# Tidy-up of host-side helpers and one buffer alias in the four-layer GNN kernel

A Trainium2 kernel in raw Bass, reviewed for correctness before it was run.

## The reference

~~~python
import numpy as np
import jax
import jax.numpy as jnp
def _softmax(x, axis=-1):
    return jax.nn.softmax(x, axis=axis)
def _gelu(x):
    return jax.nn.gelu(x, approximate=True)
def _silu(x):
    return jax.nn.silu(x)
def _sigmoid(x):
    return jax.nn.sigmoid(x)
def _layernorm(x, axis=-1, eps=1e-05):
    m = jnp.mean(x, axis=axis, keepdims=True)
    v = jnp.var(x, axis=axis, keepdims=True)
    return (x - m) / jnp.sqrt(v + eps)
def _scatter_add(tgt, idx, src, axis=0):
    return tgt.at[idx].add(src)
def _segment_sum(src, seg, n):
    return jax.ops.segment_sum(src, seg, n)
kernel_name = 'mk_gnn_preln_d4_gnn_r16_d1814d'
def setup_inputs(seed: int=0):
    np.random.seed(seed)
    _w = jnp.asarray
    def _rec_inputs():
        import jax
        import jax.numpy as jnp
        _gk = jax.random.key(seed)
        x = -2.574e-06 + 0.06228 * jax.random.normal(jax.random.fold_in(_gk, 1), (6250, 256), jnp.float32)
        _s = jax.random.randint(jax.random.fold_in(_gk, 2), (50000,), 0, 6250, jnp.int32)
        _d = jax.random.randint(jax.random.fold_in(_gk, 3), (50000,), 0, 6250, jnp.int32)
        _loop = jnp.arange(6250, dtype=jnp.int32)
        src = jnp.concatenate([_s, _d, _loop])
        dst = jnp.concatenate([_d, _s, _loop])
        _o = jnp.argsort(dst, stable=True)
        src = src[_o]
        dst = dst[_o]
        edge_weight = jax.random.uniform(jax.random.fold_in(_gk, 13), (106250,), jnp.float32, 0.0, 0.999998)
        return (x, src, dst, edge_weight)
    x, src, dst, edge_weight = _rec_inputs()
    def _L0_gnn_setup():
        import jax, jax.numpy as jnp
        import numpy as np
        MIN_NORM = 1e-15
        BALL_EPS = 1e-05
        C = 1.0
        N_NODES, N_EDGES, D_IN, D_OUT = (2500, 20000, 256, 256)
        def _sqnorm(x):
            return jnp.sum(x * x, axis=-1, keepdims=True)
        def _norm(x):
            return jnp.maximum(jnp.sqrt(_sqnorm(x)), MIN_NORM)
        def _artanh(x):
            return jnp.arctanh(jnp.clip(x, -1.0 + 1e-07, 1.0 - 1e-07))
        def _lam(x, c):
            return jnp.maximum(2.0 / jnp.maximum(1.0 - c * _sqnorm(x), MIN_NORM), MIN_NORM)
        def mobius_add(x, y, c):
            x2, y2 = (_sqnorm(x), _sqnorm(y))
            xy = jnp.sum(x * y, axis=-1, keepdims=True)
            num = (1.0 + 2.0 * c * xy + c * y2) * x + (1.0 - c * x2) * y
            den = 1.0 + 2.0 * c * xy + c * c * x2 * y2
            return num / jnp.maximum(den, MIN_NORM)
        def expmap0(u, c):
            sc = jnp.sqrt(c)
            un = _norm(u)
            return jnp.tanh(sc * un) * u / (sc * un)
        def logmap0(p, c):
            sc = jnp.sqrt(c)
            pn = _norm(p)
            return _artanh(sc * pn) * p / (sc * pn)
        def expmap(u, base, c):
            sc = jnp.sqrt(c)
            un = _norm(u)
            second = jnp.tanh(sc * _lam(base, c) * un / 2.0) * u / (sc * un)
            return mobius_add(base, second, c)
        def logmap(p, base, c):
            sub = mobius_add(-base, p, c)
            sn = _norm(sub)
            sc = jnp.sqrt(c)
            return 2.0 / (sc * _lam(base, c)) * _artanh(sc * sn) * sub / sn
        def mobius_matvec(W, x, c):
            sc = jnp.sqrt(c)
            xn = _norm(x)
            mx = x @ W.T
            mxn = _norm(mx)
            res = jnp.tanh(mxn / xn * _artanh(sc * xn)) * mx / (mxn * sc)
            is_zero = jnp.all(mx == 0.0, axis=-1, keepdims=True)
            return jnp.where(is_zero, jnp.zeros_like(res), res)
        def project(x, c):
            n = _norm(x)
            maxn = (1.0 - BALL_EPS) / jnp.sqrt(c)
            return jnp.where(n > maxn, x / n * maxn, x)
        key = jax.random.key(seed)
        k1, k2, k3, k4, k5 = jax.random.split(key, 5)
        x_tan = 0.2 * jax.random.normal(k1, (N_NODES, D_IN), jnp.float32)
        x = project(expmap0(x_tan, C), C)
        bound = 0.05 * float(np.sqrt(6.0 / (D_IN + D_OUT)))
        weight = jax.random.uniform(k2, (D_OUT, D_IN), jnp.float32, -bound, bound)
        bias = 0.01 * jax.random.normal(k3, (D_OUT,), jnp.float32)
        edge_index = jax.random.randint(k4, (2, N_EDGES), 0, N_NODES, dtype=jnp.int32)
        edge_weight = jax.random.uniform(k5, (N_EDGES,), jnp.float32)
        return {'x': x, 'weight': weight, 'bias': bias, 'edge_index': edge_index, 'edge_weight': edge_weight}
    _L0_gnn_all = _L0_gnn_setup()
    _L0_gnn_in = {k: v for k, v in _L0_gnn_all.items() if k in ('weight', 'bias')}
    del _L0_gnn_all
    def _L1_gnn_setup():
        import jax, jax.numpy as jnp
        import numpy as np
        N_NODES = 625
        N_EDGES = 20000
        D_IN = 256
        D_OUT = 256
        MAX_NORM = 0.95
        def _expmap0(u):
            un = jnp.linalg.norm(u, axis=-1, keepdims=True)
            un_c = jnp.maximum(un, 1e-15)
            return jnp.tanh(un_c) * u / un_c
        key = jax.random.key(seed)
        ks = jax.random.split(key, 7)
        x = jax.random.normal(ks[0], (N_NODES, D_IN), dtype=jnp.float32)
        edge_index = jax.random.randint(ks[1], (2, N_EDGES), 0, N_NODES, dtype=jnp.int64)
        W = jax.random.normal(ks[2], (D_OUT, D_IN), dtype=jnp.float32) * (1.0 / np.sqrt(D_IN))
        b = jax.random.normal(ks[3], (D_OUT,), dtype=jnp.float32) * 0.02
        mag_w = jax.random.normal(ks[4], (1, D_IN), dtype=jnp.float32) * 0.02
        mag_b = jax.random.normal(ks[5], (1,), dtype=jnp.float32) * 0.02
        attn_w = jax.random.normal(ks[6], (1, 2 * D_OUT), dtype=jnp.float32) * (1.0 / np.sqrt(2 * D_OUT))
        return {'x': x, 'edge_index': edge_index, 'W': W, 'b': b, 'mag_w': mag_w, 'mag_b': mag_b, 'attn_w': attn_w}
    _L1_gnn_all = _L1_gnn_setup()
    _L1_gnn_in = {k: v for k, v in _L1_gnn_all.items() if k in ('W', 'b', 'mag_w', 'mag_b', 'attn_w')}
    del _L1_gnn_all
    def _L2_gnn_setup():
        import jax, jax.numpy as jnp
        import numpy as np
        N_NODES = 6250
        N_EDGES = 200000
        D_IN = 256
        D_OUT = 256
        ALPHA = 0.2
        key = jax.random.key(seed)
        k1, k2, k3, k4 = jax.random.split(key, 4)
        inp = jax.random.normal(k1, (N_NODES, D_IN), dtype=jnp.float32)
        edge = jax.random.randint(k2, (2, N_EDGES), 0, N_NODES, dtype=jnp.int64)
        W = jax.random.normal(k3, (D_IN, D_OUT), dtype=jnp.float32) * (1.414 * np.sqrt(2.0 / (D_IN + D_OUT)))
        a = jax.random.normal(k4, (1, 2 * D_OUT), dtype=jnp.float32) * (1.414 * np.sqrt(2.0 / (1 + 2 * D_OUT)))
        return {'input': inp, 'edge': edge, 'W': W, 'a': a}
    _L2_gnn_all = _L2_gnn_setup()
    _L2_gnn_in = {k: v for k, v in _L2_gnn_all.items() if k in ('W', 'a')}
    del _L2_gnn_all
    def _L3_gnn_setup():
        import jax, jax.numpy as jnp
        import numpy as np
        N_NODES = 6250
        N_EDGES = 100000
        D_IN = 256
        D_OUT = 256
        key = jax.random.key(seed)
        k1, k2, k3, k4, k5 = jax.random.split(key, 5)
        feat = jax.random.normal(k1, (N_NODES, D_IN), dtype=jnp.float32)
        src = jax.random.randint(k2, (N_EDGES,), 0, N_NODES, dtype=jnp.int32)
        dst = jax.random.randint(k3, (N_EDGES,), 0, N_NODES, dtype=jnp.int32)
        gain = float(np.sqrt(2.0))
        limit = gain * float(np.sqrt(6.0 / (D_IN + D_OUT)))
        w_neigh = jax.random.uniform(k4, (D_OUT, D_IN), minval=-limit, maxval=limit, dtype=jnp.float32)
        w_self = jax.random.uniform(k5, (D_OUT, D_IN), minval=-limit, maxval=limit, dtype=jnp.float32)
        b_self = jnp.zeros((D_OUT,), dtype=jnp.float32)
        return {'feat': feat, 'src': src, 'dst': dst, 'w_neigh': w_neigh, 'w_self': w_self, 'b_self': b_self}
    _L3_gnn_all = _L3_gnn_setup()
    _L3_gnn_in = {k: v for k, v in _L3_gnn_all.items() if k in ('w_neigh', 'w_self', 'b_self')}
    del _L3_gnn_all
    return {'x': x, 'src': src, 'dst': dst, 'edge_weight': edge_weight, 'L0_gnn_weight': _L0_gnn_in['weight'], 'L0_gnn_bias': _L0_gnn_in['bias'], 'L1_gnn_W': _L1_gnn_in['W'], 'L1_gnn_b': _L1_gnn_in['b'], 'L1_gnn_mag_w': _L1_gnn_in['mag_w'], 'L1_gnn_mag_b': _L1_gnn_in['mag_b'], 'L1_gnn_attn_w': _L1_gnn_in['attn_w'], 'L2_gnn_W': _L2_gnn_in['W'], 'L2_gnn_a': _L2_gnn_in['a'], 'L3_gnn_w_neigh': _L3_gnn_in['w_neigh'], 'L3_gnn_w_self': _L3_gnn_in['w_self'], 'L3_gnn_b_self': _L3_gnn_in['b_self']}
def reference(x, src, dst, edge_weight, L0_gnn_weight, L0_gnn_bias, L1_gnn_W, L1_gnn_b, L1_gnn_mag_w, L1_gnn_mag_b, L1_gnn_attn_w, L2_gnn_W, L2_gnn_a, L3_gnn_w_neigh, L3_gnn_w_self, L3_gnn_b_self):
    import jax
    import jax.numpy as jnp
    def _L0_gnn_ref(x, weight, bias, edge_index, edge_weight):
        import jax, jax.numpy as jnp
        import numpy as np
        MIN_NORM = 1e-15
        BALL_EPS = 1e-05
        C = 1.0
        N_NODES, N_EDGES, D_IN, D_OUT = (2500, 20000, 256, 256)
        def _sqnorm(x):
            return jnp.sum(x * x, axis=-1, keepdims=True)
        def _norm(x):
            return jnp.maximum(jnp.sqrt(_sqnorm(x)), MIN_NORM)
        def _artanh(x):
            return jnp.arctanh(jnp.clip(x, -1.0 + 1e-07, 1.0 - 1e-07))
        def _lam(x, c):
            return jnp.maximum(2.0 / jnp.maximum(1.0 - c * _sqnorm(x), MIN_NORM), MIN_NORM)
        def mobius_add(x, y, c):
            x2, y2 = (_sqnorm(x), _sqnorm(y))
            xy = jnp.sum(x * y, axis=-1, keepdims=True)
            num = (1.0 + 2.0 * c * xy + c * y2) * x + (1.0 - c * x2) * y
            den = 1.0 + 2.0 * c * xy + c * c * x2 * y2
            return num / jnp.maximum(den, MIN_NORM)
        def expmap0(u, c):
            sc = jnp.sqrt(c)
            un = _norm(u)
            return jnp.tanh(sc * un) * u / (sc * un)
        def logmap0(p, c):
            sc = jnp.sqrt(c)
            pn = _norm(p)
            return _artanh(sc * pn) * p / (sc * pn)
        def expmap(u, base, c):
            sc = jnp.sqrt(c)
            un = _norm(u)
            second = jnp.tanh(sc * _lam(base, c) * un / 2.0) * u / (sc * un)
            return mobius_add(base, second, c)
        def logmap(p, base, c):
            sub = mobius_add(-base, p, c)
            sn = _norm(sub)
            sc = jnp.sqrt(c)
            return 2.0 / (sc * _lam(base, c)) * _artanh(sc * sn) * sub / sn
        def mobius_matvec(W, x, c):
            sc = jnp.sqrt(c)
            xn = _norm(x)
            mx = x @ W.T
            mxn = _norm(mx)
            res = jnp.tanh(mxn / xn * _artanh(sc * xn)) * mx / (mxn * sc)
            is_zero = jnp.all(mx == 0.0, axis=-1, keepdims=True)
            return jnp.where(is_zero, jnp.zeros_like(res), res)
        def project(x, c):
            n = _norm(x)
            maxn = (1.0 - BALL_EPS) / jnp.sqrt(c)
            return jnp.where(n > maxn, x / n * maxn, x)
        c = jnp.float32(C)
        N = x.shape[0]
        src, dst = (edge_index[0], edge_index[1])
        x_src = x[src]
        x_dst = x[dst]
        msg = logmap(x_src, x_dst, c)
        msg = msg * edge_weight[:, None]
        agg = jax.ops.segment_sum(msg, dst, num_segments=N)
        u = expmap(agg, x, c)
        h = mobius_matvec(weight, u, c)
        b_ball = expmap0(jnp.broadcast_to(bias, h.shape), c)
        h = mobius_add(h, b_ball, c)
        h_tan = jax.nn.relu(logmap0(h, c))
        h = expmap0(h_tan, c)
        return project(h, c)
    def _L1_gnn_ref(x, edge_index, W, b, mag_w, mag_b, attn_w):
        import jax, jax.numpy as jnp
        import numpy as np
        N_NODES = 625
        N_EDGES = 20000
        D_IN = 256
        D_OUT = 256
        MAX_NORM = 0.95
        def _expmap0(u):
            un = jnp.linalg.norm(u, axis=-1, keepdims=True)
            un_c = jnp.maximum(un, 1e-15)
            return jnp.tanh(un_c) * u / un_c
        N = x.shape[0]
        F_out = W.shape[0]
        h_raw = x @ W.T + b
        h_dir = h_raw / jnp.maximum(jnp.linalg.norm(h_raw, axis=-1, keepdims=True), 1e-12)
        h_mag = jax.nn.sigmoid(x @ mag_w.T + mag_b) * 1.5
        h = h_dir * h_mag
        src, tgt = (edge_index[0], edge_index[1])
        h_src = h[src]
        h_tgt = h[tgt]
        a_s, a_t = (attn_w[0, :F_out], attn_w[0, F_out:])
        scores = h_src @ a_s + h_tgt @ a_t
        mx = jnp.maximum(jax.ops.segment_max(scores, tgt, num_segments=N), -1000000000.0)
        ex = jnp.exp(scores - mx[tgt])
        se = jax.ops.segment_sum(ex, tgt, num_segments=N)
        attn_weights = ex / (se[tgt] + 1e-10)
        agg = jax.ops.segment_sum(h_src * attn_weights[:, None], tgt, num_segments=N)
        h_combined = h + agg
        h_poincare = _expmap0(h_combined)
        norms = jnp.linalg.norm(h_poincare, axis=1, keepdims=True)
        return jnp.where(norms > MAX_NORM, h_poincare * (MAX_NORM / (norms + 1e-08)), h_poincare)
    def _L2_gnn_ref(input, edge, W, a):
        import jax, jax.numpy as jnp
        import numpy as np
        N_NODES = 6250
        N_EDGES = 200000
        D_IN = 256
        D_OUT = 256
        ALPHA = 0.2
        N = input.shape[0]
        F_out = W.shape[1]
        src, dst = (edge[0], edge[1])
        h = input @ W
        a1, a2 = (a[0, :F_out], a[0, F_out:])
        score_src = h @ a1
        score_dst = h @ a2
        edge_e = jnp.exp(-jax.nn.leaky_relu(score_src[src] + score_dst[dst], negative_slope=ALPHA))
        e_rowsum = jax.ops.segment_sum(edge_e, src, num_segments=N)
        h_prime = jax.ops.segment_sum(edge_e[:, None] * h[dst], src, num_segments=N)
        h_prime = h_prime / e_rowsum[:, None]
        return jax.nn.elu(h_prime)
    def _L3_gnn_ref(feat, src, dst, w_neigh, w_self, b_self):
        import jax, jax.numpy as jnp
        import numpy as np
        N_NODES = 6250
        N_EDGES = 100000
        D_IN = 256
        D_OUT = 256
        n = feat.shape[0]
        summed = jax.ops.segment_sum(feat[src], dst, num_segments=n)
        deg = jax.ops.segment_sum(jnp.ones_like(dst, dtype=feat.dtype), dst, num_segments=n)
        h_neigh_raw = summed / jnp.maximum(deg, 1.0)[:, None]
        h_neigh = h_neigh_raw @ w_neigh.T
        rst = feat @ w_self.T + b_self + h_neigh
        return rst
    edge_index = jnp.stack([src, dst])
    h = jnp.maximum(_layernorm(x, axis=-1), 0.0)
    x = x + _L0_gnn_ref(h, L0_gnn_weight, L0_gnn_bias, edge_index, edge_weight)
    h = jnp.maximum(_layernorm(x, axis=-1), 0.0)
    x = x + _L1_gnn_ref(h, edge_index, L1_gnn_W, L1_gnn_b, L1_gnn_mag_w, L1_gnn_mag_b, L1_gnn_attn_w)
    h = jnp.maximum(_layernorm(x, axis=-1), 0.0)
    x = x + _L2_gnn_ref(h, edge_index, L2_gnn_W, L2_gnn_a)
    h = jnp.maximum(_layernorm(x, axis=-1), 0.0)
    x = x + _L3_gnn_ref(h, src, dst, L3_gnn_w_neigh, L3_gnn_w_self, L3_gnn_b_self)
    return x
_drawn_inputs = setup_inputs
def setup_inputs(seed=0):
    import zlib
    import numpy as np
    out = dict(_drawn_inputs(seed))
    spreads = {'L3_gnn_b_self': (0.0, 0.1)}
    factors = {'L1_gnn_mag_w': 4.215, 'L1_gnn_attn_w': 27.442, 'L1_gnn_b': 2.707}
    for name, (base, spread) in spreads.items():
        noise = np.random.default_rng([zlib.crc32(name.encode()), seed]).standard_normal(out[name].shape)
        drawn = base * np.exp(spread * noise) if base else spread * noise
        out[name] = jnp.asarray(drawn.astype(out[name].dtype))
    for name, factor in factors.items():
        out[name] = (out[name] * factor).astype(out[name].dtype)
    return out
~~~

## The kernel before

This version passed the check below.

Parts that the change does not touch are left out, as marked.

~~~python
from contextlib import ExitStack
import concourse.bass as bass
from concourse import mybir
P = 128
F32 = mybir.dt.float32
BF16 = mybir.dt.bfloat16
I32 = mybir.dt.int32
ALU = mybir.AluOpType
ACT = mybir.ActivationFunctionType
AX = mybir.AxisListType
N, D, E = 6250, 256, 106250
NB = -(-N // P)
TAIL = N - (NB - 1) * P
ET = -(-E // P)
EC = -(-ET // P)
W = D + 2
AUX, AUX2 = D, D + 1
RING = 16
HALF = RING // 2
S_REAL = ET + NB - 1
ITERS = -(-S_REAL // RING)
S = ITERS * RING
assert S - S_REAL <= 1
SH = S // 2
UN = 7
IX_EACH = 2 * (ITERS + 1)
assert ITERS % 2 == 1
assert NB % UN == 0 and SH <= 512 and TAIL > 96
OUTER = NB // UN
ACC_BANKS = 4
KEEP = 8
LAST_BIT = 6
LAST = 1 << LAST_BIT
assert NB <= LAST
AGG_BASE = (0, 2 * S, 3 * S, 4 * S)
FAR = 1 << 20
MIN_NORM, LN_EPS = 1e-15, 1e-5
CLIP = 0.99999988079071044921875
MAX_BALL = 1.0 - 1e-5
NO_SCORE = 1e30
def gnn_program(nc, x, src, dst, edge_weight, w0, bias0, w1, b1, mag_w, mag_b, attn_w, w2, a2,
                w_neigh, w_self, b_self, out):
    with ExitStack() as ctx:
        def sb(name, shape, dt=F32):
            return ctx.enter_context(nc.sbuf_tensor(name, shape, dt))
        sems = {}
        def sem(name):
            if name not in sems:
                sems[name] = ctx.enter_context(nc.semaphore(name))
            return sems[name]
        X = sb("X", [P, NB, D])
        H = sb("H", [P, NB, W])
        A = sb("A", [P, NB, W])
        G = sb("G", [P, RING, W])
        onehot = sb("onehot", [P, RING, P])
        plain = sb("plain", [P, RING, P], BF16)
        src_tab = sb("src_tab", [P, S + RING], I32)
        dst_tab = sb("dst_tab", [P, S])
        w_tab = sb("w_tab", [P, S])
        misc = sb("misc", [P, S])
        b_tab = misc[0:1, 0:S].bitcast(I32)
        same_tab = sb("same_tab", [P, S])
        bias_row = {"b1": misc[32:33, 0:D], "bs": misc[32:33, D:2 * D]}
        ones_row = misc[32:33, 2 * D:2 * D + P]
        u_sb = misc[64:64 + NB, 0:P]
        max_rows = misc[64:64 + NB, P:2 * P]
        t_rows = misc[64:64 + NB, 2 * P:3 * P]
        ix = sb("ix", [P, 2 * RING], I32)
        iota_node = sb("iota_node", [P, P])
        iota_part = sb("iota_part", [P, 1])
        ident = sb("ident", [P, P])
        wT = {n: sb(n, [P, 2, D]) for n in ("w0T", "w1T", "w2T", "wnT", "wsT")}
        zero_col = sb("zero_col", [P, 1])
        wide_rows = sb("wide_rows", [P, 4, D])
        wide = {n: wide_rows[:, j, :] for j, n in enumerate(("mag", "at_s", "at_t", "bb"))}
        wide["a_src"], wide["a_dst"] = wide["mag"], wide["at_s"]
        mag_b_col = sb("mag_b_col", [P, 1])
        vT = onehot[:, :, :].rearrange("p k e -> p (k e)")[:, 0:UN * D].rearrange("p (k d) -> p k d", k=UN)
        junk = G[:, 0:UN, 0:D]
        staged = junk
        stats = G[:, UN:, :].rearrange("p k w -> p (k w)")[:, 0:NB * 6].rearrange("p (b c) -> p b c", b=NB)
        mv = sb("mv", [P, NB, 2])
        cols = sb("cols", [P, 36, NB])
        ecols = sb("ecols", [P, 18, RING])
        zs = sb("zs", [P, RING])
        coef = sb("coef", [P, RING])
        x_flat = X[:, :, :].rearrange("p b d -> p (b d)")
        g2 = x_flat[:, 0:RING * W].rearrange("p (k w) -> p k w", k=RING)
        o = RING * W
        reset_tab = w_tab[:, :]
        oht = x_flat[:, o:o + RING * P].rearrange("p (k e) -> p k e", k=RING)
        o += RING * P
        plain2 = x_flat[:, o:o + RING * P // 2].bitcast(BF16).rearrange("p (k e) -> p k e", k=RING)
        o += RING * P // 2
        junk0 = x_flat[:, o:o + 2 * D].rearrange("p (k d) -> p k d", k=2)
        o += 2 * D
        assert o <= NB * D
        g_of, plain_of = (G, g2), (plain, plain2)
        ident_b = sb("ident_b", [P, P], BF16)
        sring = sb("sring", [P, RING])
        sring_max = sb("sring_max", [P, KEEP])
        sel_tab = w_tab[64:64 + NB, :]
        sel = sring[64:64 + NB, :]
        tiny = sb("tiny", [P, 8])
        table = nc.dram_tensor("table", [NB * P, W], F32, kind="Internal").ap()
        sel_dram = nc.dram_tensor("sel_dram", [NB, S], F32, kind="Internal").ap()
        max_dram = nc.dram_tensor("max_dram", [NB, P], F32, kind="Internal").ap()
        sums_dram = nc.dram_tensor("sums_dram", [NB, P, W], F32, kind="Internal").ap()
        psum = ctx.enter_context(nc.psum_tensor("psum", [P, 8, 512], F32))
        hot_bank = [psum[:, 6 + h, :].bitcast(BF16).rearrange("p (k e) -> p k e", k=HALF) for h in range(2)]
        turned = [psum[:, k % 4, 0:D] for k in range(UN)]
        product = [psum[:, 4 + k % 4, 0:D] for k in range(UN)]
        ncol = {}
        def col(name):
            if name not in ncol:
                ncol[name] = len(ncol)
                assert len(ncol) <= 36
            return cols[:, ncol[name], :]
        def colb(name, b):
            c = col(name)
            return c[:, bass.ds(b, 1)]
        a_flat = A[:, :, :].rearrange("p b w -> p (b w)")
        h_flat = H[:, :, :].rearrange("p b w -> p (b w)")
        running = a_flat[:, 0:KEEP * W].rearrange("p (k w) -> p k w", k=KEEP)
        own_left = a_flat[:, KEEP * W:KEEP * W + RING * P].rearrange("p (k e) -> p k e", k=RING)
        pick = a_flat[:, 0:EC * S].rearrange("p (c s) -> p c s", c=EC)
        iota_s = a_flat[:, EC * S:EC * S + S]
        sel_first = pick[64:64 + NB, EC // 2 + 1, :]
        o = 0
        rows_i, rows_f = {}, {}
        for name in ("dst", "src"):
            rows_i[name] = h_flat[:, o:o + EC * P].bitcast(I32).rearrange("p (c e) -> p c e", c=EC)
            rows_f[name] = h_flat[:, o + EC * P:o + 2 * EC * P].rearrange("p (c e) -> p c e", c=EC)
            o += 2 * EC * P
        rows_f["w"] = h_flat[:, o:o + EC * P].rearrange("p (c e) -> p c e", c=EC)
        o += EC * P
        tval = h_flat[:, o:o + EC * P].rearrange("p (c e) -> p c e", c=EC)
        o += EC * P
        tno_i = h_flat[:, o:o + EC].bitcast(I32)
        tno = h_flat[:, o + 8:o + 8 + EC]
        prev_i = h_flat[:, o + 16:o + 16 + EC].bitcast(I32)
        prev_b = h_flat[:, o + 24:o + 24 + EC].bitcast(I32)
        last_b = h_flat[:, o + 32:o + 32 + EC].bitcast(I32)
        t_start = h_flat[:, o + 40:o + 40 + EC]
        t_end = h_flat[:, o + 48:o + 48 + EC]
        iota_i = h_flat[:, o + 64:o + 64 + S].bitcast(I32)
        o += 64 + S
        wraw = h_flat[:, o:o + 4 * 2 * D].rearrange("p (n c d) -> p n c d", n=4, c=2)
        assert o + 8 * D <= NB * W and EC * S + S <= NB * W
        FULL = (ET - 1) // P
        WHOLE = ET - 1 - FULL * P
        REST = E - (ET - 1) * P
        def block_of(eng, v):
            return nc.s_assert_within(eng.snap(v & (LAST - 1)), 0, NB - 1,
                                      skip_runtime_bounds_check_because="set-up clamps the steps' blocks to NB - 1")
        block = ctx.enter_context(nc.Block())
        def sweep(eng, chain, step, then=None):
            with eng.Fori(0, OUTER) as i:
                for k in range(UN):
                    ins = step(i * UN + k, k)
                ins.then_inc(chain.sem, 1)
            chain.n += OUTER
            eng.wait_ge(chain.sem, chain.n)
        class Chain:
            def __init__(self, eng, name):
                self.eng, self.sem, self.n, self.turn, self.each = eng, sem(name), 0, None, 0
            def __call__(self, ins):
                ins.then_inc(self.sem, 1)
                self.n += 1
                self.eng.wait_ge(self.sem, self.n if self.turn is None else self.turn * self.each + self.n)
            def loop_begin(self, i, each):
                self.turn, self.each, self.first = i, each, self.n
            def loop_end(self, turns):
                assert self.n - self.first == self.each, self.n - self.first
                self.n = self.first + turns * self.each
                self.turn = None
        def landed(eng, i, base, shift, k):
            if base:
                eng.wait_ge(sem(f"gathered{k}"), i * 16 + 16 * (ITERS // 2 + 1 + (base // S - 1) * ITERS + 1 + shift // RING))
            else:
                eng.wait_ge(sem(f"gathered{k + shift % (2 * RING)}"), i * 16 + 16 * (shift // (2 * RING) + 1))
        def blk(t, b, lo=0, hi=D):
            return t[:, bass.ds(b, 1), lo:hi].rearrange("p b d -> p (b d)")
        @block.sync
        def _(sp):
            def rows_in(name, dram, t):
                sp.dma_start(t[:, 0:FULL, :], dram[0:FULL * P * P].rearrange("(c p e) -> p c e", c=FULL, p=P)).then_inc(sem("edges_in"), 16)
                sp.dma_start(t[0:WHOLE, FULL, :], dram[FULL * P * P:(ET - 1) * P].rearrange("(p e) -> p e", e=P)).then_inc(sem("edges_in"), 16)
                sp.dma_start(t[WHOLE:WHOLE + 1, FULL, 0:REST], dram[(ET - 1) * P:E].rearrange("(p e) -> p e", p=1)).then_inc(sem("edges_in"), 16)
            sp.wait_ge(sem("edges_padded"), 6)
            rows_in("dst", dst, rows_i["dst"])
            rows_in("src", src, rows_i["src"])
            rows_in("w", edge_weight, rows_f["w"])
            last_of = dst[P - 1:P - 1 + (ET - 2) * P + 1:P]
            with nc.allow_non_contiguous_dma(reason="one number of each tile"):
                sp.dma_start(prev_i[1:P, 0:1], last_of[0:P - 1].rearrange("(p c) -> p c", c=1)).then_inc(sem("edges_in"), 16)
                for c in range(1, EC):
                    n = min(P, ET - c * P)
                    sp.dma_start(prev_i[0:n, c:c + 1], last_of[c * P - 1:c * P - 1 + n].rearrange("(p c) -> p c", c=1)).then_inc(sem("edges_in"), 16)
            for n, w in enumerate((w0, w1, w_neigh, w_self)):
                sp.dma_start(wraw[:, n], w.rearrange("(c p) d -> p c d", p=P)).then_inc(sem("weights_in"), 16)
            sp.dma_start(wT["w2T"][:, :, :], w2.rearrange("(c p) d -> p c d", p=P)).then_inc(sem("weights_in"), 16)
            sp.dma_start(bias_row["b1"], b1.rearrange("(p d) -> p d", p=1)).then_inc(sem("weights_in"), 16)
            sp.dma_start(bias_row["bs"], b_self.rearrange("(p d) -> p d", p=1)).then_inc(sem("weights_in"), 16)
            sp.dma_start(wide["bb"], bias0.rearrange("(p d) -> p d", p=1).to_broadcast([P, D])).then_inc(sem("weights_in"), 16)
            for name, row in (("mag", mag_w), ("at_s", attn_w[:, 0:D]), ("at_t", attn_w[:, D:2 * D])):
                sp.dma_start(wide[name], row.to_broadcast([P, D])).then_inc(sem("vectors_in"), 16)
# ... lines 208 to 217 left out
            def store_sum(i, v, k, dram, ring, name, first):
                out_ = dram[bass.ds(block_of(sp, v), 1)]
                sp.wait_ge(sem(name), i * RING + (first + k + 1))
                sp.sem_inc(sem("sp_go"), 1)
                if ring is running:
                    sp.dma_start(out_.rearrange("o p w -> (o p) w"), ring[:, k % KEEP, :],
                                 cond=v >> LAST_BIT).then_inc(sem(f"stored{k % KEEP}"), 16)
                else:
                    sp.dma_start(out_.rearrange("o (p c) -> (o p) c", c=1), ring[:, k % KEEP:k % KEEP + 1],
                                 cond=v >> LAST_BIT).then_inc(sem(f"stored{k % KEEP}"), 16)
            def all_stored(passed):
# ... lines 229 to 440 left out
        def _(act):
            chain = Chain(act, "act_step")
            def func(out_, in_, f, **kw):
                kw.setdefault("bias", zero_col[:, 0:1])
                return act.activation(out_, in_, f, **kw)
            act.sem_inc(sem("turned_kept"), UN)
            act.sem_inc(sem("hot_kept"), 2)
# ... lines 448 to 506 left out
            def square_sums(source, name, go, n, done):
                act.wait_ge(sem(go), n)
                with act.Fori(0, OUTER) as i:
                    for k in range(UN):
                        b = i * UN + k
                        if k == 0:
                            act.wait_ge(sem("sq_turn"), sq[0] * OUTER + i + 1)
                        ins = func(vT[:, k, :], blk(source, b), ACT.Square, accum_out=colb(name, b))
                    ins.then_inc(sem("sq_turn"), 1)
                sq[0] += 1
                act.wait_ge(sem("sq_turn"), sq[0] * OUTER + 1)
                act.sem_inc(sem(done), 1)
            sq = [0]
            act.sem_inc(sem("sq_turn"), 1)
            rstd(0)
# ... lines 522 to 556 left out
            group_layer0(0, ITERS - 1, True)
            def node_func(n, out_, in_, f, **kw):
                act.wait_ge(sem("arg_ready"), n)
                func(out_, in_, f, **kw).then_inc(sem("value_ready"), 1)
            def node_logs(n, c):
                act.wait_ge(sem("arg_ready"), n)
                func(col("ln_p"), col(c), ACT.Ln, bias=tiny[:, 1:2])
                func(col("ln_m"), col(c), ACT.Ln, bias=tiny[:, 1:2], scale=-1.0).then_inc(sem("value_ready"), 1)
            square_sums(A, "aa", "sq_go", 1, "sq_done")
            node_func(1, col("f0"), col("f0"), ACT.Sqrt)
            node_func(2, col("f0"), col("f0"), ACT.Tanh)
            square_sums(A, "vv", "sq_go", 2, "sq_done")
            keep_turned(0)
            square_sums(A, "mm", "sq_go", 3, "sq_done")
            node_func(3, tiny[:, 3:4], tiny[:, 2:3], ACT.Sqrt)
            node_func(4, tiny[:, 4:5], tiny[:, 3:4], ACT.Tanh)
# ... lines 573 to 575 left out
            node_func(8, col("f3"), col("f3"), ACT.Tanh)
            square_sums(A, "aa", "sq_go", 4, "sq_done")
            node_func(9, col("f0"), col("f0"), ACT.Sqrt)
            node_logs(10, "f1")
            act.wait_ge(sem("log_ready"), 1)
            with act.Fori(0, OUTER) as i:
# ... lines 582 to 584 left out
                ins.then_inc(sem("tan_ready"), 1)
            square_sums(A, "xa", "tan_ready", OUTER, "sq_done")
            node_func(11, col("f0"), col("f0"), ACT.Sqrt)
            node_func(12, col("f1"), col("f0"), ACT.Tanh)
# ... lines 589 to 591 left out
            keep_turned(1)
            square_sums(H, "mm", "sq_go", 5, "sq_done")
            node_func(14, col("f0"), col("f0"), ACT.Sqrt)
            first_indices(S)
# ... lines 596 to 605 left out
            scored_pass(1, 2 * S, 1)
            square_sums(A, "aa", "sq_go", 6, "sq_done")
            node_func(15, col("f0"), col("f0"), ACT.Sqrt)
            node_func(16, col("f1"), col("f0"), ACT.Tanh)
# ... lines 610 to 630 left out
        def _(dve):
# ... lines 632 to 668 left out
            for c in range(EC):
                ins = ts(pick[:, c, :], iota_s, t_start[:, c:c + 1], None, ALU.is_ge)
            chain(ins)
            for c in range(EC):
                ins = stt(pick[:, c, :], iota_s, t_end[:, c:c + 1], pick[:, c, :], ALU.is_le, ALU.mult)
            ins.then_inc(sem("tiles_picked"), 1)
            dve.wait_ge(sem("weights_turned"), 1)
            for n, name in enumerate(("w0T", "w1T", "wnT", "wsT")):
                ins = dve.tensor_copy(wT[name][:, :, :].rearrange("p c d -> p (c d)"), psum[:, 4 + n, :])
            ins.then_inc(sem("weights_kept"), 1)
            dve.wait_ge(sem("tables_summed"), 1)
            for h in range(2):
                a, z = h * SH, h * SH + SH
                dve.tensor_copy(src_tab[:, a:z], psum[:, 2 + h, 0:SH])
                dve.tensor_copy(w_tab[:, a:z], psum[:, 4 + h, 0:SH])
                chain(tt(iota_s[:, a:z], iota_s[:, a:z], psum[:, 6 + h, 0:SH], ALU.subtract))
                chain(stt(dst_tab[:, a:z], iota_s[:, a:z], -float(P), psum[:, h, 0:SH], ALU.mult, ALU.add))
            ts(sel_first, iota_s[64:64 + NB, :], 64.0, iota_part[64:64 + NB, 0:1], ALU.add, ALU.is_equal)
            dve.memset(same_tab[:, 0:1], 0.0)
            chain(tt(same_tab[:, 1:S], iota_s[:, 1:S], iota_s[:, 0:S - 1], ALU.is_equal))
            chain(ts(iota_s[0:1, :], iota_s[0:1, :], float(NB - 1), None, ALU.min))
            chain(ts(b_tab[:, S - 1:S], iota_s[0:1, S - 1:S], 0.0, None, ALU.add))
            chain(ts(iota_s[0:1, :], iota_s[0:1, :], float(LAST), None, ALU.add))
            chain(stt(b_tab[:, 0:S - 1], same_tab[0:1, 1:S], -float(LAST), iota_s[0:1, 0:S - 1], ALU.mult, ALU.add))
            dve.sem_inc(sem("tables_kept"), 1)
            def layernorm(n):
                sweep(dve, chain, lambda b, k: dve.bn_stats(out=blk(stats, b, 0, 6), in_=blk(X, b)))
                m0, m1, v0, v1 = stats[:, :, 1], stats[:, :, 4], stats[:, :, 2], stats[:, :, 5]
                tt(col("t0"), m0, m1, ALU.add)
                tt(col("t1"), v0, v1, ALU.add)
                chain(tt(col("t2"), m0, m1, ALU.subtract))
                ts(mv[:, :, 0], col("t0"), 0.5, None, ALU.mult)
                chain(stt(col("t2"), col("t2"), 0.25, col("t2"), ALU.mult, ALU.mult))
                chain(stt(mv[:, :, 1], col("t1"), 1.0 / D, col("t2"), ALU.mult, ALU.add))
                dve.sem_inc(sem("var_ready"), 1)
                dve.wait_ge(sem("std_ready"), n + 1)
                chain(dve.reciprocal(col("rstd"), col("std")))
                stt(col("nmr"), mv[:, :, 0], -1.0, col("rstd"), ALU.mult, ALU.mult).then_inc(sem("rstd_ready"), 1)
                dve.wait_ge(sem("h_ready"), OUTER * (n + 1))
            def compare(out_, first, op):
                return tt(out_, iota_node[:, :].rearrange("p (o n) -> p o n", o=1).to_broadcast([P, HALF, P]),
                          dst_tab[:, bass.ds(first, HALF)].rearrange("p (s o) -> p s o", o=1).to_broadcast([P, HALF, P]), op)
            def free_slot(i, each, first, k):
                dve.wait_ge(sem(f"stored{k % KEEP}"), i * (each // KEEP * 16) + ((first + k) // KEEP * 16 + 16))
            def add_sum(i, each, shift, agg, k):
                dve.wait_ge(sem("slot_used"), i * each + (2 * RING + AGG_BASE[agg] + shift + k + 1))
                free_slot(i, each, AGG_BASE[agg] + shift, k)
                dve.wait_ge(sem("added"), i * each + (ACC_BANKS + agg * S + shift + k))
                stt(running[:, k % KEEP, :], running[:, (k - 1) % KEEP, :], same_tab[:, bass.ds(i * each + (shift + k), 1)],
                    psum[:, k % ACC_BANKS, 0:W], ALU.mult, ALU.add).then_inc(sem("added"), 1)
            def guard(out_, in_, least=MIN_NORM ** 2):
                chain(ts(out_, in_, least, None, ALU.max))
            calls = [0]
            def scalar_func(ins):
                ins.then_inc(sem("arg_ready"), 1)
                calls[0] += 1
                dve.wait_ge(sem("value_ready"), calls[0])
            sq = [0, 0]
            def ask_squares():
                dve.sem_inc(sem("sq_go"), 1)
            def got_squares():
                sq[1] += 1
                dve.wait_ge(sem("sq_done"), sq[1])
            def rows(source, k_scale, b):
                return ts(blk(source, b), blk(source, b), colb(k_scale, b), None, ALU.mult)
            dve.wait_ge(sem("x_in"), 32)
            layernorm(0)
            dve.wait_ge(sem("x2_ready"), 1)
            dve.memset(H[:, :, AUX2], 0.0)
            chain(dve.tensor_copy(H[:, :, AUX], col("x2")))
            dve.sem_inc(sem("rows_ready"), 1)
            ec = [ecols[:, n, :] for n in range(18)]
            def plain_hots(i, shift, par):
                for h in range(2):
                    dve.wait_ge(sem("hot"), i * 2 * RING + (shift + h * HALF + HALF))
                    compare(plain_of[par][:, h * HALF:h * HALF + HALF, :], i * 2 * RING + (shift + h * HALF),
                            ALU.is_equal).then_inc(sem("plain_hot"), 1)
            def own_dot(i, shift, par, k):
                dve.wait_ge(sem("own_row"), i * 2 * RING + (RING + shift + k + 1))
                landed(dve, i, 0, shift, k)
                dve.wait_ge(sem("own_used"), i * 2 * RING + (shift + k + 1))
                own = psum[:, 4 + k % 2, 0:D + 1]
                dve.tensor_copy(ec[0][:, k:k + 1], own[:, D:D + 1])
                stt(junk0[:, k % 2, :], own[:, 0:D], 1.0, g_of[par][:, k, 0:D], ALU.mult, ALU.mult,
                    accum_out=ec[1][:, k:k + 1]).then_inc(sem("own_used"), 1)
            def edge_numbers(i, g, par, last=False):
                n = i * 2 + (g + 1)
                dve.wait_ge(sem("own_used"), i * 2 * RING + (2 + (g + 1) * RING))
                y2 = g_of[par][:, :, AUX]
                chain(stt(ec[2], ec[1], -2.0, y2, ALU.mult, ALU.add))
                ts(g_of[par][:, :, AUX2], ec[2], 1.0, None, ALU.add)
                tt(ec[4], ec[0], y2, ALU.mult)
                chain(tt(ec[3], ec[2], ec[0], ALU.add))
                chain(stt(ec[5], ec[1], -2.0, ec[4], ALU.mult, ALU.add))
                chain(ts(ec[5], ec[5], 1.0, 0.0, ALU.add, ALU.max))
                chain(ts(ec[6], ec[5], MIN_NORM, None, ALU.max))
                chain(dve.reciprocal(ec[7], ec[6]))
                stt(ec[8], ec[3], 0.0, ec[7], ALU.max, ALU.mult)
                chain(tt(ec[6], ec[5], ec[7], ALU.mult))
                chain(tt(ec[9], ec[8], ec[6], ALU.mult))
                ts(ec[9], ec[9], MIN_NORM ** 2, None, ALU.max).then_inc(sem("sn2"), 1)
                dve.wait_ge(sem("sn"), n)
                ts(ec[13], ec[10], CLIP, None, ALU.min).then_inc(sem("sn_clipped"), 1)
                chain(dve.reciprocal(ec[11], ec[10]))
                chain(stt(ec[12], ec[11], 0.5, ec[7], ALU.mult, ALU.mult))
                chain(tt(ec[12], ec[12], w_tab[:, bass.ds(i * 2 * RING + g * RING, RING)], ALU.mult))
                if not last:
                    plain_hots(i, (g + 1) * RING, 1 - par)
                dve.wait_ge(sem("logs"), n)
                chain(tt(ec[16], ec[14], ec[15], ALU.subtract))
                tt(coef[:, :], ec[16], ec[12], ALU.mult).then_inc(sem("coefs"), 1)
            dve.wait_ge(sem(f"stored{KEEP - 1}"), 16)
            dve.wait_ge(sem("running_full"), 16)
# ... lines 782 to 798 left out
            chain(ts(col("om"), col("x2"), -1.0, 1.0, ALU.mult, ALU.add))
            chain(ts(col("t0"), col("om"), MIN_NORM, None, ALU.max))
            chain(dve.reciprocal(col("t1"), col("t0")))
            chain(ts(col("t1"), col("t1"), 2.0, MIN_NORM, ALU.mult, ALU.max))
            ts(col("hl"), col("t1"), 0.5, None, ALU.mult)
            chain(dve.reciprocal(col("r"), col("t1")))
            chain(ts(col("r"), col("r"), 2.0, None, ALU.mult))
            chain(ts(col("t0"), A[:, :, AUX2], -1.0, None, ALU.mult))
            sweep(dve, chain, lambda b, k: rows(A, "om", b))
            sweep(dve, chain, lambda b, k: stt(blk(A, b), blk(H, b), colb("t0", b), blk(A, b), ALU.mult, ALU.add))
            ask_squares()
            def dots(source, other, name):
# ... lines 811 to 821 left out
            got_squares()
            scalar_func(ts(col("f0"), col("aa"), MIN_NORM ** 2, None, ALU.max))
            chain(tt(col("t1"), col("f0"), col("r"), ALU.mult))
            chain(ts(col("t1"), col("t1"), MIN_NORM, None, ALU.max))
            chain(dve.reciprocal(col("t2"), col("t1")))
            scalar_func(tt(col("f0"), col("t1"), col("hl"), ALU.mult))
# ... lines 828 to 832 left out
            def mobius(x2, y2, xy):
# ... lines 834 to 836 left out
                chain(stt(col("t1"), col(xy), 2.0, col("t1"), ALU.mult, ALU.add))
                chain(ts(col("t1"), col("t1"), 1.0, MIN_NORM, ALU.add, ALU.max))
                chain(dve.reciprocal(col("inv"), col("t1")))
            mobius("x2", col("y2"), "xy")
            chain(tt(col("al"), col("num1"), col("inv"), ALU.mult))
            chain(tt(col("be"), col("om"), col("kk"), ALU.mult))
            chain(tt(col("be"), col("be"), col("inv"), ALU.mult))
            sweep(dve, chain, lambda b, k: rows(A, "be", b))
            sweep(dve, chain, lambda b, k: stt(blk(A, b), blk(H, b), colb("al", b), blk(A, b), ALU.mult, ALU.add))
            ask_squares()
            got_squares()
            dve.sem_inc(sem("v_ready"), 1)
            def keep_products(n, step):
                with dve.Fori(0, OUTER) as i:
                    for k in range(UN):
                        dve.wait_ge(sem("product"), i * UN + (n * NB + k + 1))
                        step(i * UN + k, k).then_inc(sem("product_kept"), 1)
                dve.wait_ge(sem("product_kept"), UN + (n + 1) * NB)
            keep_products(0, lambda b, k: dve.tensor_copy(blk(A, b), product[k]))
# ... lines 856 to 858 left out
            got_squares()
            scalar_func(ts(tiny[:, 2:3], tiny[:, 2:3], MIN_NORM ** 2, None, ALU.max))
            scalar_func(dve.reciprocal(tiny[:, 5:6], tiny[:, 3:4]))
            chain(tt(tiny[:, 5:6], tiny[:, 5:6], tiny[:, 4:5], ALU.mult))
# ... lines 863 to 866 left out
            def artanh_of_norm():
                scalar_func(ts(col("f1"), col("f0"), CLIP, None, ALU.min))
                chain(tt(col("t3"), col("ln_p"), col("ln_m"), ALU.subtract))
                chain(ts(col("t3"), col("t3"), 0.5, None, ALU.mult))
            scalar_func(ts(col("f0"), col("vv"), MIN_NORM ** 2, None, ALU.max))
            artanh_of_norm()
            chain(dve.reciprocal(col("t4"), col("f0")))
            chain(tt(col("t3"), col("t3"), col("t4"), ALU.mult))
            scalar_func(ts(col("f2"), col("mm"), MIN_NORM ** 2, None, ALU.max))
            scalar_func(tt(col("f3"), col("f2"), col("t3"), ALU.mult))
            chain(dve.reciprocal(col("t4"), col("f2")))
# ... lines 878 to 886 left out
            chain(tt(col("be"), col("be"), col("inv"), ALU.mult))
            sweep(dve, chain, lambda b, k: rows(A, "al", b))
            sweep(dve, chain, lambda b, k: stt(blk(A, b), wide["bb"], colb("be", b), blk(A, b), ALU.mult, ALU.add))
            ask_squares()
            got_squares()
            scalar_func(ts(col("f0"), col("aa"), MIN_NORM ** 2, None, ALU.max))
            artanh_of_norm()
            chain(dve.reciprocal(col("t4"), col("f0")))
            chain(tt(col("f2"), col("t3"), col("t4"), ALU.mult))
            dve.sem_inc(sem("log_ready"), 1)
            got_squares()
            scalar_func(ts(col("f0"), col("xa"), MIN_NORM ** 2, None, ALU.max))
            scalar_func(ts(col("t0"), col("f0"), 1.0, None, ALU.mult))
            chain(dve.reciprocal(col("t1"), col("f0")))
            chain(tt(col("t1"), col("t1"), col("f1"), ALU.mult))
            chain(tt(col("t2"), col("t1"), col("f0"), ALU.mult))
            chain(ts(col("t2"), col("t2"), MIN_NORM, None, ALU.max))
            chain(dve.reciprocal(col("t2"), col("t2")))
            chain(ts(col("t2"), col("t2"), MAX_BALL, 1.0, ALU.mult, ALU.min))
            chain(tt(col("t1"), col("t1"), col("t2"), ALU.mult))
            dve.wait_ge(sem("x_in"), 64)
            sweep(dve, chain, lambda b, k: stt(blk(X, b), blk(A, b), colb("t1", b), blk(X, b), ALU.mult, ALU.add))
            layernorm(1)
            dve.wait_ge(sem("vectors_in"), 16 * 3)
# ... lines 911 to 915 left out
            got_squares()
            scalar_func(ts(col("f0"), col("mm"), 1e-24, None, ALU.max))
            chain(dve.reciprocal(col("t1"), col("f0")))
            chain(stt(col("t1"), col("mag"), 1.5, col("t1"), ALU.mult, ALU.mult))
            sweep(dve, chain, lambda b, k: rows(H, "t1", b))
            dots(H, lambda b: wide["at_s"], "ss")
            dots(H, lambda b: wide["at_t"], "st")
            dve.memset(H[:, :, AUX], 1.0)
            chain(dve.tensor_copy(H[:, :, AUX2], col("ss")))
            dve.sem_inc(sem("rows_ready"), 1)
            chain(ts(reset_tab, same_tab[:, :], -1.0, 2 * NO_SCORE, ALU.add, ALU.mult))
            chain(dve.memset(sring_max[:, :], -NO_SCORE))
            dve.sem_inc(sem("max_start"), 1)
            dve.sem_inc(sem("max_kept"), 1)
            with dve.Fori(0, ITERS) as i:
# ... lines 931 to 934 left out
                for half in range(2):
                    k0 = half * HALF
                    for q in range(2):
                        dve.wait_ge(sem("masked_turned"), i * 4 + (half * 2 + q + 5))
                        dve.tensor_reduce(ecols[:, half, 4 * q:4 * q + 4],
                                          psum[:, half * 2 + q, :].rearrange("p (a b) -> p a b", a=4), AX.X,
                                          ALU.max).then_inc(sem("maxed"), 1)
                    dve.wait_ge(sem("maxed"), i * 4 + (half * 2 + 6))
                    for k in range(k0, k0 + HALF):
                        dve.wait_ge(sem("max_kept"), i * RING + (k + 1))
                        free_slot(i, RING, S, k)
                        stt(sring_max[:, k % KEEP:k % KEEP + 1], sring_max[:, (k - 1) % KEEP:(k - 1) % KEEP + 1],
                            reset_tab[:, bass.ds(i * RING + k, 1)], ecols[:, half, k - k0:k - k0 + 1],
                            ALU.add, ALU.max).then_inc(sem("max_kept"), 1)
            dve.sem_inc(sem("u_ready"), 1)
            dve.wait_ge(sem("u_psum"), 1)
            chain(dve.tensor_copy(t_rows, psum[0:NB, 4, 0:P]))
            dve.wait_ge(sem("max_back"), 16)
            chain(tt(max_rows, max_rows, t_rows, ALU.add))
            chain(ts(max_rows, max_rows, -1e9, None, ALU.max))
            tt(u_sb, t_rows, max_rows, ALU.subtract).then_inc(sem("u_turned"), 1)
            def scored_pass(n, base, agg, leaky):
                def own_number(i, step):
                    k = step % RING
                    if k % 4 == 0:
                        dve.wait_ge(sem("own_numbers"), i * RING + (RING + (n - 1) * S + step + 4))
                    stt(own_left[:, k, :], plain[:, k, :], 1.0,
                        psum[:, 4 + k // 4, k % 4 * P:k % 4 * P + P], ALU.mult, ALU.mult,
# ... lines 963 to 1009 left out
            chain(dve.reciprocal(col("t0"), col("t0")))
            sweep(dve, chain, lambda b, k: stt(blk(A, b), blk(A, b), colb("t0", b), blk(H, b), ALU.mult, ALU.add))
            ask_squares()
            got_squares()
            scalar_func(ts(col("f0"), col("aa"), MIN_NORM ** 2, None, ALU.max))
            scalar_func(ts(col("t0"), col("f0"), 1.0, None, ALU.mult))
            chain(dve.reciprocal(col("t1"), col("f0")))
# ... lines 1017 to 1024 left out
            chain(tt(col("t1"), col("t1"), col("t4"), ALU.mult))
            sweep(dve, chain, lambda b, k: stt(blk(X, b), blk(A, b), colb("t1", b), blk(X, b), ALU.mult, ALU.add))
            layernorm(2)
            dve.sem_inc(sem("v_ready"), 1)
# ... lines 1029 to 1039 left out
            chain(dve.reciprocal(col("t0"), A[:, :, AUX]))
            sweep(dve, chain, lambda b, k: rows(A, "t0", b))
            sweep(dve, chain, lambda b, k: ts(blk(H, b), blk(A, b), 0.0, None, ALU.min))
            dve.sem_inc(sem("elu_min"), 1)
            sweep(dve, chain, lambda b, k: stt(blk(X, b), blk(A, b), 0.0, blk(X, b), ALU.max, ALU.add))
            dve.wait_ge(sem("elu_exp"), OUTER)
            sweep(dve, chain, lambda b, k: stt(blk(X, b), blk(H, b), -1.0, blk(X, b), ALU.add, ALU.add))
            layernorm(3)
            chain(dve.memset(H[:, :, AUX:W], 1.0))
# ... lines 1049 to 1060 left out
            dve.wait_ge(sem("sums_back"), 64)
            chain(ts(col("t0"), A[:, :, AUX], 1.0, None, ALU.max))
            chain(dve.reciprocal(col("t0"), col("t0")))
            sweep(dve, chain, lambda b, k: rows(A, "t0", b))
            dve.sem_inc(sem("v_ready"), 1)
            keep_products(4, lambda b, k: tt(blk(H, b), blk(H, b), product[k], ALU.add))
            sweep(dve, chain, lambda b, k: tt(blk(X, b), blk(X, b), blk(H, b), ALU.add))
            dve.sem_inc(sem("x_final"), 1)
_INS = ["x", "src", "dst", "edge_weight", "L0_gnn_weight", "L0_gnn_bias", "L1_gnn_W", "L1_gnn_b", "L1_gnn_mag_w",
        "L1_gnn_mag_b", "L1_gnn_attn_w", "L2_gnn_W", "L2_gnn_a", "L3_gnn_w_neigh", "L3_gnn_w_self", "L3_gnn_b_self"]
def kernel(**inputs):
# ... lines 1072 to 1076 left out
    for name in _INS:
        a = _np.ascontiguousarray(inputs[name])
        arrays[f"in_{name}"] = a
        args.append(nc.dram_tensor(f"in_{name}", a.shape, mybir.dt.from_np(a.dtype), kind="ExternalInput").ap())
    args.append(nc.dram_tensor("out_0", (N, D), F32, kind="ExternalOutput").ap())
# ... lines 1082 to 1084 left out
~~~

## The change

The edit cleans up the Python that builds the program and should leave the emitted instructions as they were. The alias `reset_tab` moves up beside the other views of the set-up tables. `sweep` loses an unused parameter and the vector program loses an unused helper, `guard`. The counter of completed square-sum requests becomes a one-element list with a clearer name.

~~~diff
--- before.py
+++ after.py
@@ -64,8 +64,9 @@
         ones_row = misc[32:33, 2 * D:2 * D + P]
         u_sb = misc[64:64 + NB, 0:P]
         max_rows = misc[64:64 + NB, P:2 * P]
         t_rows = misc[64:64 + NB, 2 * P:3 * P]
+        reset_tab = w_tab[:, :]
         ix = sb("ix", [P, 2 * RING], I32)
         iota_node = sb("iota_node", [P, P])
         iota_part = sb("iota_part", [P, 1])
         ident = sb("ident", [P, P])
@@ -86,9 +87,8 @@
         coef = sb("coef", [P, RING])
         x_flat = X[:, :, :].rearrange("p b d -> p (b d)")
         g2 = x_flat[:, 0:RING * W].rearrange("p (k w) -> p k w", k=RING)
         o = RING * W
-        reset_tab = w_tab[:, :]
         oht = x_flat[:, o:o + RING * P].rearrange("p (k e) -> p k e", k=RING)
         o += RING * P
         plain2 = x_flat[:, o:o + RING * P // 2].bitcast(BF16).rearrange("p (k e) -> p k e", k=RING)
         o += RING * P // 2
@@ -153,9 +153,9 @@
         def block_of(eng, v):
             return nc.s_assert_within(eng.snap(v & (LAST - 1)), 0, NB - 1,
                                       skip_runtime_bounds_check_because="set-up clamps the steps' blocks to NB - 1")
         block = ctx.enter_context(nc.Block())
-        def sweep(eng, chain, step, then=None):
+        def sweep(eng, chain, step):
             with eng.Fori(0, OUTER) as i:
                 for k in range(UN):
                     ins = step(i * UN + k, k)
                 ins.then_inc(chain.sem, 1)
@@ -715,21 +715,19 @@
                 free_slot(i, each, AGG_BASE[agg] + shift, k)
                 dve.wait_ge(sem("added"), i * each + (ACC_BANKS + agg * S + shift + k))
                 stt(running[:, k % KEEP, :], running[:, (k - 1) % KEEP, :], same_tab[:, bass.ds(i * each + (shift + k), 1)],
                     psum[:, k % ACC_BANKS, 0:W], ALU.mult, ALU.add).then_inc(sem("added"), 1)
-            def guard(out_, in_, least=MIN_NORM ** 2):
-                chain(ts(out_, in_, least, None, ALU.max))
             calls = [0]
             def scalar_func(ins):
                 ins.then_inc(sem("arg_ready"), 1)
                 calls[0] += 1
                 dve.wait_ge(sem("value_ready"), calls[0])
-            sq = [0, 0]
+            squares = [0]
             def ask_squares():
                 dve.sem_inc(sem("sq_go"), 1)
             def got_squares():
-                sq[1] += 1
-                dve.wait_ge(sem("sq_done"), sq[1])
+                squares[0] += 1
+                dve.wait_ge(sem("sq_done"), squares[0])
             def rows(source, k_scale, b):
                 return ts(blk(source, b), blk(source, b), colb(k_scale, b), None, ALU.mult)
             dve.wait_ge(sem("x_in"), 32)
             layernorm(0)
~~~

## The check

The check is the build for the chip, then a run in the instruction-level simulator with its race detector on. The run must end, and the outputs must be finite and agree with the reference within bounds. The ways it can end:

A. it passes
B. a data race: two accesses to the same memory (SBUF, PSUM or DRAM) that nothing orders, a PSUM bank conflict among them
C. a semaphore race: a wait that different increments can meet, or an increment or clear that is not ordered with a wait and can change what the wait sees
D. deadlock or hang: instructions wait on each other for ever, whether the build finds the cycle, the simulator stops, or the run times out
E. NaN or inf turns up in an output or on the way
F. wrong values: finite, but they differ from the reference by more than the check allows
G. a read of memory that was never written or still holds another tile's data, or an access out of bounds
H. the build refuses the kernel: no space, an operand or instruction that the hardware rules do not allow, or a check of the builder such as low-precision accumulation
I. the chip stops the program with an error

## The review, before the run

Every edited line is Python that runs while the program is built. The question is whether any emitted instruction, address, wait value or name lookup changes.

**`reset_tab`.** The alias is still `w_tab[:, :]`, a view that allocates nothing. At its new place `w_tab = sb("w_tab", [P, S])` has already run, four statements before `misc`, so the name is bound. The order of the `sb(...)` calls does not change, so every SBUF address stays the same. The old line stood between `o = RING * W` and the `oht` slice but did not use `o`, so `oht`, `plain2` and `junk0` keep their offsets.

The sharing of `w_tab` is also as before:
- The layer-0 weights are read in `edge_numbers` through `w_tab[:, bass.ds(...)]`.
- The vector engine later overwrites the table with `chain(ts(reset_tab, same_tab[:, :], ...))`. The same engine does both, and the write is followed by its own chain wait.
- `sel_tab` still views partitions 64 to 112 of the same tensor.
- With ET = 831 and NB = 49, S_REAL is 879, ITERS is 55 and S is 880. The last `reset_tab` column read is 54·16 + 15 = 879, which is in bounds.

**`sweep`.** The body never read `then`. It still puts one increment on the last instruction of each of OUTER = 7 trips, adds 7 to `chain.n` and waits for that value. Every visible call passes exactly `dve, chain, lambda`. No call shown passes a fourth argument or `then=`.

**`squares`.** The old list had two entries, and `got_squares` used only `sq[1]`. The new list starts at 0, is raised before the wait and is mutated in place, so no `nonlocal` is needed. The wait values stay 1, 2, 3 and so on.

Counting both sides of `sq_done`:
- The scalar engine's visible calls of `square_sums` are seven: `aa`, `vv`, `mm`, `aa`, `xa`, `mm`, `aa`. Each of these calls does one `sem_inc` of `sq_done`.
- Seven `got_squares()` calls are visible, so the waits run from 1 to 7.
- The go values 1 to 6 on `sq_go` come from `ask_squares`, which is untouched. The `xa` call waits on `tan_ready` instead.

The scalar engine has its own `sq = [0]` in its own function. It drives `sq_turn` with `sq[0] * OUTER + i + 1`. The rename on the vector side cannot reach it, because the two functions never shared that list.

**`guard`.** Its definition emitted nothing until called. The clamps in view are written out, for example `scalar_func(ts(col("f0"), col("aa"), MIN_NORM ** 2, None, ALU.max))`. In that example the clamp carries the `arg_ready` increment for the scalar engine, which `guard` did not attach. Its removal drops no chain increment and no clamp, provided nothing calls it.

**Name collisions.** `squares` does not collide with `square_sums`, `ask_squares` or `got_squares`. `rows` and `calls` are untouched.

**Everything else.** PSUM bank use, the DMA counts on `stored*` and `gathered*`, `Chain.loop_begin` and `loop_end`, dtypes and numerics have no edited line. They carry over from a version that passed the check. No emitted instruction, address or wait value changes, so the race detector would see the same accesses and the same ordering.

**Least trusted place.** This is the removal of names whose every use cannot be seen. A leftover `guard(...)`, `sq[0]` in the vector program, or `then=` in an omitted part would raise a Python error at build time. The visible code argues against that: all seven square waits go through `got_squares`, the clamps are inlined, and all visible sweeps take three arguments. With no such leftover, the emitted program is identical to the one before.

Chances: A 96%, B 0.7%, C 0.4%, D 0.5%, E 0.2%, F 0.5%, G 0.3%, H 1.3%, I 0.1%.

Forecast: A

## The result

The version passed the check.

## Which parts matter

Each of these was run through the same check:

- the change without its part at lines 90 to 90 (from `reset_tab = w_tab[:, :]`) of the kernel before: passed the check

## Why

The edit holds because, where its code is shown, none of its lines changes an emitted instruction, address or wait value. The kernel before passed the same check, so the places to look are a broken name, a wrong view and a shifted count.

**The alias.** `reset_tab = w_tab[:, :]` is a view and allocates nothing. Its new place stands below `w_tab = sb("w_tab", [P, S])`, so the name is bound, and no `sb(...)` call moves. The old line sat between `o = RING * W` and the `oht` slice but did not touch `o`, so the offsets of `oht`, `plain2` and `junk0` stay.

The vector engine writes the table in `chain(ts(reset_tab, same_tab[:, :], -1.0, 2 * NO_SCORE, ALU.add, ALU.mult))`. `chain` waits for that write before the later reads through `bass.ds(i * RING + k, 1)`. The last column is 54·16 + 15 = 879, inside S = 880.

Placed above `w_tab`, the line would have failed with an undefined name while the program was built. A different base tensor would have changed the addresses of the max pass.

The run without the part at line 90 also passed. With the old binding back and the new one kept, both name the same view, so the deletion of the old line does not matter to the check.

**The counter.** `got_squares` raises `squares[0]` from 0 before it waits, so the seven visible calls wait for `sq_done` at 1 to 7. The seven visible `square_sums` calls each do one `act.sem_inc(sem(done), 1)`.

- A start at 1 would hang (not run). In code order the scalar engine's first `square_sums` comes before `node_func(1, ...)`, and the vector engine's first `got_squares()` comes before its first `scalar_func`. The vector engine would wait for `sq_done` 2 while the scalar engine waits for `arg_ready` 1, which that vector wait holds back.
- A rise after the wait would make the first wait a wait for 0, and `aa` could be read before the scalar engine wrote it (not run).
- A leftover `sq[1]` would be an undefined name in the vector function, because the scalar engine's `sq = [0]` is local to its own function (not run).

**The parameter.** The body of `sweep` never read `then`, and the visible calls pass three arguments. Each sweep still adds OUTER = 7 to `chain.n` and emits one increment in each of 7 trips. Dropping the line `chain.n += OUTER` would have made the following waits too weak (not run).

**The helper.** `guard` emitted a clamp only when called, and no call is visible. The clamps in view are written out, such as `scalar_func(ts(col("f0"), col("aa"), MIN_NORM ** 2, None, ALU.max))`. A remaining call would have stopped the build with an undefined name.

**What is not settled.** No comparison of the two emitted programs is shown. The pass indicates that no leftover use of a removed name stopped the build. The one partial run left out the deletion at line 90; the changes to the counter, the parameter and the helper were not run separately.

## On a chip

No chip run is shown, and by the code the edit adds no instruction, so whatever a chip run of the earlier version would leave open stays open here. The written-bits of PSUM are not such a point: the Trainium skill's "PSUM — Partial Sum Buffer" page says they persist from kernel to kernel, but here each accumulation group's first matmul has `start=True`, so bits left by an earlier kernel do not reach its sums.

## The review in hindsight

The forecast was right. The deciding step was to ask "whether any emitted instruction, address, wait value or name lookup changes" and then answer it edit by edit. The unchanged start at 0 and the raise before the wait settled the edited value that goes into a semaphore wait, and the count of seven visible `square_sums` against seven visible `got_squares()` agreed with it. The note that the scalar engine keeps its own `sq` closed the likeliest name mix-up.

One statement is wrong but harmless. The review says the `w_tab` allocation runs "four statements before `misc`". In the code `w_tab = sb("w_tab", [P, S])` stands directly before `misc = sb("misc", [P, S])`. The conclusion needs only that it stands above the alias, which it does.

The least trusted place, a leftover use of a removed name, was a fair choice. It is a failure that a removal can bring without any change to the hardware schedule, and the pass shows that it did not stop the build.

## What to carry to other kernels

In a tidy-up of kernel-building Python, sort each edit by what it can change: an emitted instruction, an allocation order, a count that becomes a wait value, or a name. For a renamed counter, check its start value, whether it is raised before the wait, and that the increments match the waits. For a moved view, check that its base is already allocated and that no running offset is involved. For removed helpers and parameters, search every use, including same-named variables in other engines' functions.
